# A change to a kernel

A Trainium2 kernel in Tile. Each change is traced through the code before it is run; then its result is given, and at the end why.

## The inputs

From the reference program:

~~~python
kernel_name = 'mk_perceiver_d4_seqx_r4_ac1f24'
~~~

The reference program's inputs, by name, type and shape:

~~~text
x: float32 [16, 64, 256]
ctx_768: float32 [16, 1024, 192]
mask_BxS2_bk0: bool [16, 1024]
L0_xattn_Wq: float32 [256, 256]
L0_xattn_Wk: float32 [256, 192]
L0_xattn_Wv: float32 [256, 192]
L0_xattn_Wo: float32 [256, 256]
L0_attn_ln_w: float32 [256]
L0_attn_ln_b: float32 [256]
L0_attn_in_proj_w: float32 [1288, 256]
L0_attn_conv_w: float32 [768, 4]
L0_attn_conv_b: float32 [768]
L0_attn_dt_bias: float32 [8]
L0_attn_A_log: float32 [8]
L0_attn_D: float32 [8]
L0_attn_norm_w: float32 [512]
L0_attn_out_proj_w: float32 [256, 512]
L0_ffn_gate_w: float32 [8, 256]
L0_ffn_up_w: float32 [8, 256, 256]
L0_ffn_up_b: float32 [8, 256]
L0_ffn_down_w: float32 [8, 256, 256]
L0_ffn_down_b: float32 [8, 256]
L0_ffn_sh_up_w: float32 [256, 256]
L0_ffn_sh_up_b: float32 [256]
L0_ffn_sh_down_w: float32 [256, 256]
L0_ffn_sh_down_b: float32 [256]
L1_xattn_Wq: float32 [256, 512]
L1_xattn_Wk: float32 [192, 512]
L1_xattn_Wv: float32 [192, 512]
L1_xattn_Wo: float32 [512, 256]
L1_xattn_bo: float32 [256]
L1_attn_norm_w: float32 [256]
L1_attn_in_proj_w: float32 [1024, 256]
L1_attn_in_proj_b: float32 [1024]
L1_attn_conv_w: float32 [512, 512, 4]
L1_attn_conv_b: float32 [512]
L1_attn_out_proj_w: float32 [256, 512]
L1_attn_out_proj_b: float32 [256]
L1_attn_A_log: float32 [512, 16]
L1_attn_D_param: float32 [512]
L1_attn_dt: float32 [512]
L1_attn_B_param: float32 [512, 16]
L1_attn_C_param: float32 [512, 16]
L1_ffn_gate_w: float32 [8, 256]
L1_ffn_w1: float32 [8, 256, 1024]
L1_ffn_b1: float32 [8, 1024]
L1_ffn_w2: float32 [8, 1024, 256]
L1_ffn_b2: float32 [8, 256]
L2_xattn_Wq: float32 [256, 512]
L2_xattn_Wk: float32 [192, 512]
L2_xattn_Wv: float32 [192, 512]
L2_xattn_Wo: float32 [512, 256]
L2_xattn_bo: float32 [256]
L2_attn_in_proj_w: float32 [1024, 256]
L2_attn_conv_w: float32 [512, 1, 4]
L2_attn_conv_b: float32 [512]
L2_attn_x_proj_w: float32 [48, 512]
L2_attn_dt_proj_w: float32 [512, 16]
L2_attn_dt_proj_b: float32 [512]
L2_attn_A_log: float32 [512, 16]
L2_attn_D: float32 [512]
L2_attn_norm_w: float32 [512]
L2_attn_out_proj_w: float32 [256, 512]
L2_ffn_gate_w: float32 [8, 256]
L2_ffn_correction_bias: float32 [8]
L2_ffn_Wg: float32 [8, 256, 128]
L2_ffn_Wu: float32 [8, 256, 128]
L2_ffn_Wd: float32 [8, 128, 256]
L2_ffn_Wg_s: float32 [256, 128]
L2_ffn_Wu_s: float32 [256, 128]
L2_ffn_Wd_s: float32 [128, 256]
L3_xattn_ln_x_g: float32 [192]
L3_xattn_ln_x_b: float32 [192]
L3_xattn_ln_l_g: float32 [256]
L3_xattn_ln_l_b: float32 [256]
L3_xattn_qn_g: float32 [64]
L3_xattn_kn_g: float32 [64]
L3_xattn_Wq: float32 [256, 256]
L3_xattn_Wkv: float32 [512, 192]
L3_xattn_Wlkv: float32 [512, 256]
L3_xattn_Wo: float32 [256, 256]
L3_xattn_bo: float32 [256]
L3_attn_Wq: float32 [256, 256]
L3_attn_Wk: float32 [256, 256]
L3_attn_Wv: float32 [256, 256]
L3_attn_Wo: float32 [256, 256]
L3_ffn_wg: float32 [256, 8]
L3_ffn_w1: float32 [8, 256, 1024]
L3_ffn_b1: float32 [8, 1024]
L3_ffn_w2: float32 [8, 1024, 256]
L3_ffn_b2: float32 [8, 256]
~~~

## The kernel

This version passes the check below. Parts that the changes do not touch are left out, as marked.

~~~python
from contextlib import ExitStack
import concourse.bass as bass
import concourse.tile as tile
from concourse import bass_utils, mybir
from concourse._compat import with_exitstack
from concourse.masks import make_identity
F32 = mybir.dt.float32
U8 = mybir.dt.uint8
AF = mybir.ActivationFunctionType
ALU = mybir.AluOpType
AX = mybir.AxisListType
PSUM = bass.MemoryType.PSUM
P = 128
B, TQ, D = 16, 64, 256
N = B * TQ
NT = N // P
S, C = 1024, 192
C1 = C - P
NKC = S // P
class Table:
    def __init__(self, *entries):
        self.at, self.n = {}, 0
        for name, width in entries:
            self.at[name] = (self.n, self.n + width)
            self.n += width
# ... lines 26 to 34 left out
    ("L3_xattn_ln_x_g", 2), ("L3_xattn_ln_x_b", 2), ("L3_xattn_ln_l_g", 2), ("L3_xattn_ln_l_b", 2),
    ("L3_xattn_qn_g", 1), ("L3_xattn_kn_g", 1),
    ("L3_ffn_b1", 64),
)
ROWS = Table(
    ("L0_ffn_sh_down_b", D), ("L1_xattn_bo", D), ("L1_attn_out_proj_b", D), ("L2_xattn_bo", D), ("L3_xattn_bo", D)
)
BCS = Table(("L0_attn_dt_bias", 8), ("L0_attn_A_log", 8), ("L0_attn_D", 8), ("L2_ffn_correction_bias", 8))
def bc(ap, axis, n):
    ap = ap.unsqueeze(axis)
# ... lines 45 to 50 stand in the diff
        self.set_order(False)
        nc = self.nc
        self.const = ctx.enter_context(tc.tile_pool(name="const", bufs=1))
        self.resid = ctx.enter_context(tc.tile_pool(name="resid", bufs=1))
        self.wpool = ctx.enter_context(tc.tile_pool(name="w", bufs=5))
        self.small = ctx.enter_context(tc.tile_pool(name="small", bufs=2))
        self.ident = self.const.tile([P, P], F32, name="ident")
        make_identity(nc, self.ident)
        self.ones = self.const.tile([P, P], F32, name="ones")
        nc.vector.memset(self.ones, 1.0)
        self.mhalf = self.const.tile([P, 64], F32, name="mhalf")
        nc.vector.memset(self.mhalf, -0.5)
        self.pcol = self.const.tile([P, COLS.n], F32, name="pcol")
        nc.scalar.dma_start(out=self.pcol, in_=a["pcol"])
        self.prow = self.const.tile([1, ROWS.n], F32, name="prow")
        nc.scalar.dma_start(out=self.prow, in_=a["prow"])
        self.pbc = self.const.tile([P, BCS.n], F32, name="pbc")
        nc.scalar.dma_start(out=self.pbc, in_=a["pbc"].to_broadcast([P, BCS.n]))
        self.downb = self.const.tile([8, 3, D], F32, name="downb")
        nc.scalar.dma_start(out=self.downb, in_=a["downb"])
        self.make_masks()
        self.X = self.resid.tile([P, NT, D], F32, name="X")
        self.xn = self.resid.tile([P, NT, D], F32, name="xn")
        self.xnT = self.resid.tile([P, 2, N], F32, name="xnT")
        self.rctx = self.resid.tile([P, B, NKC], F32, name="rctx")
# ... lines 76 to 98 left out
    def col(self, name, i=0, n=1, p=P):
        lo, hi = COLS.at[name]
        return self.pcol[:p, lo + i : lo + i + n]
    def cols(self, name):
        lo, hi = COLS.at[name]
        return self.pcol[:, lo:hi]
    def row(self, name):
        lo, hi = ROWS.at[name]
        return self.prow[:, lo:hi]
    def bcast(self, name):
        lo, hi = BCS.at[name]
        return self.pbc[:, lo:hi]
    def w(self, src, shape, name):
# ... lines 112 to 125 stand in the diff
        self.in_order(self.nc.tensor.transpose(out, in_, self.ident))
    def copy(self, i, out, in_):
        if i % 2 == 0:
            self.nc.vector.tensor_copy(out, in_)
        else:
            self.nc.scalar.copy(out, in_)
    def rsqrt(self, out, in_, scale, eps, n):
        nc = self.nc
        t = self.small.tile([P, 64], F32, tag="rs", name="rs")
# ... lines 135 to 141 stand in the diff
        rs = self.small.tile([P, NT], F32, tag="rstd", name="rstd")
# ... lines 143 to 149 stand in the diff
            )
    def to_T(self, dst, src, pool, tag, w=None, b=None):
        for g in range(2):
            for c in range(2):
                ps = pool.tile([P, 512], F32, tag=tag, name="psT")
                for k in range(4):
                    self.nc.tensor.transpose(
                        ps[:, k * P : (k + 1) * P], src[:, 4 * g + k, c * P : (c + 1) * P], self.ident
                    )
                out = dst[:, c, g * 512 : (g + 1) * 512]
                if w is None:
                    self.copy(c, out, ps)
                elif b is None:
                    self.nc.vector.tensor_scalar(out, ps, self.col(w, c), None, ALU.mult)
                else:
                    self.nc.vector.tensor_scalar(out, ps, self.col(w, c), self.col(b, c), ALU.mult, ALU.add)
    def xattn_pools(self, es, L):
        tc = self.tc
        return (
            es.enter_context(tc.tile_pool(name=f"{L}one", bufs=1)),
            es.enter_context(tc.tile_pool(name=f"{L}two", bufs=2)),
            es.enter_context(tc.tile_pool(name=f"{L}thr", bufs=3)),
            es.enter_context(tc.tile_pool(name=f"{L}ps_s", bufs=2, space=PSUM)),
            es.enter_context(tc.tile_pool(name=f"{L}ps_t", bufs=2, space=PSUM)),
            es.enter_context(tc.tile_pool(name=f"{L}ps_o", bufs=1, space=PSUM)),
        )
    def load_ctxT(self, pool, b):
        cT = pool.tile([P, S + 512], F32, tag="cT", name="cT")
        self.nc.sync.dma_start(out=cT, in_=self.a["ctxT"][b])
        return cT[:, :S], cT[:, S:]
    def ctx_sigma(self, b, cx):
        nc = self.nc
        st = self.small.tile([P, NKC, 6], F32, tag="st", name="st")
        mv = self.small.tile([P, NKC, 2], F32, tag="mv", name="mv")
        for j in range(NKC):
            nc.vector.bn_stats(st[:, j, :], cx[:, j, :])
            nc.vector.bn_aggr(mv[:, j, :], st[:, j, :])
        self.rsqrt(self.rctx[:, b, :], mv[:, :, 1], 1.0, 1e-5, NKC)
    def scores_exp(self, ps, pr, sm):
        nc = self.nc
        nm = self.small.tile([P, 1], F32, tag="nm", name="nm", bufs=4)
        nc.vector.tensor_reduce(nm, ps, AX.X, ALU.max, negate=True)
        nc.scalar.activation(pr, ps, AF.Exp, bias=nm, accum_out=sm)
    def transpose_keys(self, dst, pr, pool):
        for jh in range(2):
            pt = pool.tile([P, 512], F32, tag="t", name="pst")
            for j in range(4):
                jj = jh * 4 + j
                self.tr(pt[:, j * P : (j + 1) * P], pr[:, jj * P : (jj + 1) * P])
            self.copy(jh, dst[:, jh * 4 : jh * 4 + 4, :], pt.rearrange("p (j q) -> p j q", q=P))
    def xattn_direct(self, L):
        nc, tc, a = self.nc, self.tc, self.a
        H = 16
        wq = self.w(a[f"{L}_Wq"].rearrange("(k p) n -> p k n", p=P), [P, 2, D], "wq")
# ... lines 204 to 206 left out
        with ExitStack() as es:
            one = es.enter_context(tc.tile_pool(name=f"{L}one", bufs=1))
            two = es.enter_context(tc.tile_pool(name=f"{L}two", bufs=2))
            thr = es.enter_context(tc.tile_pool(name=f"{L}thr", bufs=3))
            ps_s = es.enter_context(tc.tile_pool(name=f"{L}ps_s", bufs=2, space=PSUM))
            ps_t = es.enter_context(tc.tile_pool(name=f"{L}ps_t", bufs=3, space=PSUM))
            ps_o = es.enter_context(tc.tile_pool(name=f"{L}ps_o", bufs=1, space=PSUM))
            own = one.tile([P, 2], F32, name="own")
            nc.vector.tensor_reduce(
                own, self.ident.rearrange("p (g h d) -> p h g d", h=2, d=16), AX.XY, ALU.add
# ... lines 217 to 219 left out
            nc.gpsimd.tensor_tensor(eye2, self.ident[:, :TQ], self.ident[:, TQ:], ALU.add)
            spread = one.tile([P, 2, P], F32, name="spread")
            nc.gpsimd.memset(spread, 0.0)
            for e in range(2):
                for h in range(2):
                    c0 = 32 * (2 * e + h)
                    nc.gpsimd.memset(spread[64 * h : 64 * h + 64, e, c0 : c0 + 32], 1.0)
            vs = []
            for i in range(2):
                v = one.tile([P, NKC, H, 32], F32, name=f"v{i}")
                nc.gpsimd.memset(v, 0.0)
                vs.append(v)
            self.layernorm(self.xn, self.X)
            self.to_T(self.xnT, self.xn, ps_t, "t")
            qb = one.tile([P, 2, B, 2, TQ], F32, name="qb")
            for g in range(2):
                for m in range(2):
                    ps = ps_t.tile([P, 512], F32, tag="t", name="psq")
                    for k in range(2):
                        self.mm(
                            ps, wq[:, k, m * P : (m + 1) * P], self.xnT[:, k, g * 512 : (g + 1) * 512], k == 0, k == 1
                        )
                    src = ps.rearrange("p (b q) -> p b q", q=TQ)
                    bs = slice(g * 8, g * 8 + 8)
                    nc.vector.tensor_scalar(qb[:, m, bs, 0, :], src, own[:, 0:1], None, ALU.mult)
                    nc.scalar.mul(qb[:, m, bs, 1, :], src, own[:, 1:2])
            ctxs, kTs, sums, os_ = {}, {}, {}, {}
            both = ps_o.tile([P, 2, 4, TQ], F32, name="o")
            def project(b, piece):
                if piece == 0:
                    ctxs[b] = self.load_ctxT(two, b)
                    kTs[b] = two.tile([P, 2, S], F32, tag="kT", name="kT")
                c0, c1 = ctxs[b]
                ps = [ps_t.tile([P, 512], F32, tag="t", name="psp") for _ in range(2)]
                if piece < 2:
                    ms = slice(piece * P, (piece + 1) * P)
                    for n in range(2):
                        self.mm(ps[n], wk[:, 0, ms], c0[:, n * 512 : (n + 1) * 512], True, False)
                    for n in range(2):
                        rows = slice(n * 64, (n + 1) * 64)
                        self.mm(ps[n], wk[rows, 1, ms], c1[rows, :], False, True)
                    for n in range(2):
                        nc.scalar.copy(kTs[b][:, piece, n * 512 : (n + 1) * 512], ps[n])
                else:
                    jh = piece - 2
                    v = vs[b % 2]
                    for n in range(2):
                        for i in range(2):
                            j = 4 * n + 2 * jh + i
                            self.mm(ps[n][:, i * D : (i + 1) * D], c0[:, j * P : (j + 1) * P], wv[:, 0, :], i == 0, False)
                    for i in range(2):
                        for n in range(2):
                            rows, jj = slice(n * 64, (n + 1) * 64), 2 * jh + i
                            self.mm(
                                ps[n][:, i * D : (i + 1) * D],
                                c1[rows, jj * P : (jj + 1) * P],
                                wv[rows, 1, :],
                                False,
                                i == 1,
                            )
                    for n in range(2):
                        j = 4 * n + 2 * jh
                        nc.vector.tensor_copy(
                            v[:, j : j + 2, :, :16], ps[n].rearrange("p (i h d) -> p i h d", i=2, d=16)
                        )
# ... lines 285 to 294 left out
            def exps(b, c, e, ps):
                if b not in sums:
                    sums[b] = two.tile([P, 2, 4], F32, tag="sums", name="sums")
                pr = thr.tile([P, S], F32, tag="pr", name="pr", bufs=4)
# ... lines 299 to 311 left out
            def divide(b):
                ri = two.tile([P, 2, 4], F32, tag="ri", name="ri")
                nc.vector.reciprocal(ri, sums[b])
                rd = two.tile([P, 2, 4, TQ], F32, tag="rd", name="rd")
                nc.gpsimd.tensor_tensor(
                    rd.rearrange("p e c q -> p (e c) q"),
                    bc(eye2, 1, 8),
                    bc(ri.rearrange("p e c -> p (e c)"), 2, TQ),
                    ALU.mult,
                )
                pb = ps_t.tile([P, 512], F32, tag="t", name="pb")
                for e in range(2):
                    self.mm(pb[:, : 4 * TQ], spread[:, e, :], rd[:, e], e == 0, e == 1)
                rb = two.tile([P, 4, TQ], F32, tag="rb", name="rb")
                nc.scalar.copy(rb, pb[:, : 4 * TQ].rearrange("p (c q) -> p c q", q=TQ))
                if b % 2 == 0:
                    os_[b // 2] = two.tile([P, 4, 2, TQ], F32, tag="oT", name="oT")
                nc.vector.tensor_tensor(os_[b // 2][:, :, b % 2, :], both[:, b % 2], rb, ALU.mult)
# ... lines 330 to 340 left out
            last = None
            for i, (b, c) in enumerate(steps):
# ... lines 343 to 346 left out
                pT = thr.tile([P, NKC, 2, P], F32, tag="pT", name="pT")
# ... lines 348 to 360 left out
                prs, last = nxt, (b, c, pT)
# ... lines 362 to 365 left out
    def xattn_folded(self, L):
        nc, tc, a = self.nc, self.tc, self.a
        H, DK = 8, 64
        wq = self.w(a[f"{L}_Wq"].rearrange("(k p) n -> p k n", p=P), [P, 2, 512], "wq")
# ... lines 370 to 374 left out
        with ExitStack() as es:
            one = es.enter_context(tc.tile_pool(name=f"{L}one", bufs=1))
            two = es.enter_context(tc.tile_pool(name=f"{L}two", bufs=2))
            thr = es.enter_context(tc.tile_pool(name=f"{L}thr", bufs=3))
            ps_s = es.enter_context(tc.tile_pool(name=f"{L}ps_s", bufs=2, space=PSUM))
            ps_t = es.enter_context(tc.tile_pool(name=f"{L}ps_t", bufs=2, space=PSUM))
# ... lines 381 to 384 left out
            qws, ctxs, cxs, sums, pTs, outs, ocs = {}, {}, {}, {}, {}, {}, {}
            def queries(g, m):
                if m == 0:
                    qws[g] = two.tile([P, 2, G, H, TQ], F32, tag="qw", name="qw", bufs=1)
                tok = slice(g * T, (g + 1) * T)
# ... lines 390 to 406 left out
            def load(b):
# ... lines 408 to 412 left out
                pTs[b] = two.tile([P, NKC, 512], F32, tag="pT", name="pT")
                sums[b] = two.tile([P, 4], F32, tag="sums", name="sums")
            def scores(b, r):
# ... lines 416 to 427 left out
                pr = thr.tile([P, S], F32, tag="pr", name="pr")
# ... lines 429 to 439 left out
            def diag(b):
                ri = two.tile([P, 4], F32, tag="ri", name="ri")
                nc.vector.reciprocal(ri, sums[b])
                rd = one.tile([P, 4, P], F32, tag="rd", name="rd")
                nc.gpsimd.tensor_tensor(rd, bc(self.ident, 1, 4), bc(ri, 2, P), ALU.mult)
                return rd
            def divide(b, rd):
                pb = ps_t.tile([P, 512], F32, tag="t", name="pb")
                self.mm(pb, self.ones, rd)
                rb = one.tile([P, 512], F32, tag="rb", name="rb")
                nc.scalar.copy(rb, pb)
                if b % G2 == 0:
                    ocs[b // G2] = one.tile([P, 2, H, T2], F32, tag="oc", name="oc")
                ts = slice(b % G2 * TQ, (b % G2 + 1) * TQ)
                for i, o in enumerate(outs[b]):
                    nc.vector.tensor_tensor(
                        ocs[b // G2][:, i, :, ts],
                        o.rearrange("p (h q) -> p h q", q=TQ),
                        rb.rearrange("p (h q) -> p h q", q=TQ),
                        ALU.mult,
                    )
            def output(g2):
                oc = ocs[g2]
                oT = one.tile([P, 4, T2], F32, tag="oT", name="oT")
# ... lines 464 to 487 left out
            pr = scores(0, 0)
# ... lines 489 to 512 left out
        nm = self.small.tile([P, 1], F32, tag="nm", name="nm", bufs=4)
        sm = self.small.tile([P, 1], F32, tag="sm", name="sm", bufs=4)
        ri = self.small.tile([P, 1], F32, tag="ri", name="ri", bufs=4)
        nc.vector.tensor_reduce(nm, ps, AX.X, ALU.max, negate=True)
        nc.scalar.activation(out, ps, AF.Exp, bias=nm, accum_out=sm)
        nc.vector.reciprocal(ri, sm)
        nc.vector.tensor_scalar(out, out, ri, None, ALU.mult)
    def mamba2(self):
        nc, tc, a = self.nc, self.tc, self.a
        L = "L0_attn"
        HD, NH = 64, 8
        w_in = a[f"{L}_in_proj_wT"].rearrange("(k p) n -> p k n", p=P)
        wx = self.w(w_in[:, :, 512:1280], [P, 2, 768], "wx")
# ... lines 526 to 528 left out
        with ExitStack() as es:
# ... lines 530 to 575 left out
            for t in range(NT):
# ... lines 577 to 591 left out
                m = two.tile([P, NH, P], F32, tag="mm", name="m")
# ... lines 593 to 608 left out
                sq = self.small.tile([P, 1], F32, tag="sq", name="sq")
                nc.scalar.activation(z, y, AF.Square, accum_out=sq)
                rs = self.small.tile([P, 1], F32, tag="rsy", name="rsy")
                self.rsqrt(rs, sq, 1.0 / 512, 1e-5, 1)
                pt = mid.tile([P, 512], F32, tag="m", name="pt")
# ... lines 614 to 619 left out
                po = mid.tile([P, 512], F32, tag="m", name="po")
# ... lines 621 to 633 left out
        nc.scalar.activation(l, l, AF.Exp, scale=-1.0)
# ... lines 635 to 647 left out
    def mamba_conv(self):
        nc, tc, a = self.nc, self.tc, self.a
        L = "L1_attn"
# ... lines 651 to 653 left out
        with ExitStack() as es:
# ... lines 655 to 690 left out
            sq = one.tile([P, NT], F32, name="sq")
            rs = one.tile([P, NT], F32, name="rs1")
# ... lines 693 to 744 left out
    def out_proj(self, oT, wo, pool, bias=None, rs=None):
# ... lines 746 to 758 left out
    def mamba1(self):
        nc, tc, a = self.nc, self.tc, self.a
        L = "L2_attn"
        NS, Q, TK, G = 16, 4, 256, 4
        w_in = self.w(a[f"{L}_in_proj_wT"].rearrange("(k p) n -> p k n", p=P), [P, 2, 1024], "w_in")
        wx = self.w(a[f"{L}_x_proj_wT"].rearrange("(k p) n -> p k n", p=P), [P, 4, 48], "wx")
        wdt = self.w(a[f"{L}_dt_proj_wT"], [NS, 512], "wdt")
        wo = self.w(a[f"{L}_out_proj_wT"].rearrange("(k p) n -> p k n", p=P), [P, 4, D], "wo")
        with ExitStack() as es:
# ... lines 768 to 835 left out
            for c in range(4):
# ... lines 837 to 848 left out
                for hf in range(2):
                    pt = mid.tile([P, 512], F32, tag="m", name="ptd")
# ... lines 851 to 859 left out
            ps_b = es.enter_context(tc.tile_pool(name=f"{L}ps_b", bufs=3, space=PSUM))
            ps_f = es.enter_context(tc.tile_pool(name=f"{L}ps_f", bufs=1, space=PSUM))
            sone = es.enter_context(tc.tile_pool(name=f"{L}sone", bufs=1))
# ... lines 863 to 865 left out
            for i in range(2):
                dA = sone.tile([P, 2, 2, G, P], F32, name=f"dA{i}")
                nc.gpsimd.memset(dA, 0.0)
                dAs.append(dA)
            unit = 0
            for q in range(Q):
                tq = slice(q * TK, (q + 1) * TK)
                py = ps_y.tile([P, 2, 2, TK], F32, tag="y", name="py")
                for g in range(NS // G):
                    pc = ps_c.tile([P, 2, G, P], F32, tag="c", name="pc")
                    dBT = []
                    for t in range(2):
                        tt = 2 * q + t
                        d = sthr.tile([P, G, 512], F32, tag="dBT", name="dBT")
                        for n in range(G):
                            nn = g * G + n
                            self.mm(pc[:, t, n, :], sel[:, nn, :], Cr[:, tt * P : (tt + 1) * P])
                            nc.gpsimd.tensor_scalar(d[:, n, :], duT[:, tt, :], Bt[:, tt, nn : nn + 1], None, ALU.mult)
                        dBT.append(d)
                    for cp in range(2):
# ... lines 886 to 888 left out
                        for ci in range(2):
                            c = 2 * cp + ci
                            src = dls[c][:, tq].rearrange("p (t b s) -> p t b s", t=2, b=2)[:, :, :, 1:]
                            for n in range(G):
                                nn = g * G + n
                                nc.scalar.activation(
                                    dA[:, ci, :, n, :].rearrange("p t (b s) -> p t b s", b=2)[:, :, :, 1:],
                                    src,
                                    AF.Exp,
                                    scale=wA[:, c, nn : nn + 1],
                                )
                            for t in range(2):
                                pb = ps_b.tile([P, G * P], F32, tag="b", name="pb")
                                for n in range(G):
                                    nc.tensor.transpose(
                                        pb[:, n * P : (n + 1) * P], dBT[t][:, n, c * P : (c + 1) * P], self.ident
                                    )
                                nc.vector.tensor_tensor_scan(
                                    h[:, ci, t].rearrange("p n s -> p (n s)"),
                                    dA[:, ci, t].rearrange("p n s -> p (n s)"),
                                    pb,
# ... lines 910 to 915 left out
                        for n in range(G):
                            self.mm(py[:, cp], self.ident, h[:, :, :, n, :], g == 0 and n == 0, False)
                yg = sone.tile([P, 4, TK], F32, tag="yg", name="yg")
                sq = sone.tile([P, 4, TK], F32, tag="sq", name="sqy")
# ... lines 920 to 922 left out
                nc.scalar.activation(sq, yg, AF.Square)
                pf = ps_f.tile([P, 512], F32, tag="f", name="pf")
                for t in range(2):
                    for c in range(4):
                        self.mm(pf[:, t : t + 1], sq[:, c, t * P : (t + 1) * P], self.ones[:, 0:1], c == 0, c == 3)
                rs = self.small.tile([P, 2], F32, tag="rs2", name="rs2")
                nc.vector.tensor_copy(rs, pf[:, 0:2])
                self.rsqrt(rs, rs, 1.0 / 512, 1e-8, 2)
                for t in range(2):
                    tt = 2 * q + t
                    po = ps_f.tile([P, 512], F32, tag="f", name="po")
                    for c in range(4):
                        self.mm(po[:, :D], yg[:, c, t * P : (t + 1) * P], wo[:, c, :], c == 0, c == 3)
                    nc.vector.scalar_tensor_tensor(
                        self.X[:, tt, :], po[:, :D], rs[:, t : t + 1], self.X[:, tt, :], ALU.mult, ALU.add
                    )
    def rms(self, x, pool, heads, bufs=1):
        nc = self.nc
        sq = pool.tile([P, heads, 64], F32, tag="sq", name="sq", bufs=bufs)
        rn = self.small.tile([P, heads], F32, tag="rn", name="rn")
        p, j, h, _ = x.shape
        nc.gpsimd.tensor_tensor(sq.rearrange("p (j h) d -> p j h d", j=j), x, x, ALU.mult)
        nc.vector.tensor_reduce(rn, sq, AX.X, ALU.add)
        nc.gpsimd.tensor_scalar(rn, rn, 1.0 / 64, 1e-16, ALU.mult, ALU.max)
        nc.gpsimd.tensor_tensor(rn, rn, self.mhalf[:, :heads], ALU.pow)
# ... lines 948 to 959 stand in the diff
            two = es.enter_context(tc.tile_pool(name=f"{L}two", bufs=2))
            dram = es.enter_context(tc.tile_pool(name=f"{L}dram", bufs=1, space=bass.MemoryType.DRAM))
            mid = es.enter_context(tc.tile_pool(name=f"{L}mid", bufs=5, space=PSUM))
            ps_s = es.enter_context(tc.tile_pool(name=f"{L}ps_s", bufs=1, space=PSUM))
            d_off = dram.tile([B, KEYS], F32, name="d_off")
            mask8 = two.tile([B, S], U8, tag="pr", name="mask8")
            nc.scalar.dma_start(out=mask8, in_=a["mask"])
            off = two.tile([B, S], F32, tag="pr", name="off")
            nc.vector.tensor_copy(off, mask8)
            nc.vector.tensor_scalar(off, off, 1.0, -1e30, ALU.subtract, ALU.mult)
            nc.sync.dma_start(out=d_off[:, :S], in_=off)
# ... lines 971 to 974 left out
            for i in range(2):
                for hh in range(2):
                    nc.sync.dma_start(out=halves[i, :, S + hh * 64 : S + hh * 64 + 64], in_=pad[:, (i + hh) % 2, :])
# ... lines 978 to 980 left out
            pb = mid.tile([P, 512], F32, tag="m", name="pbx")
            for k, n in enumerate((P, C1)):
                bk = one.tile([P, P], F32, name=f"bk{k}")
                nc.vector.tensor_scalar(bk, self.ones, self.col(f"{L}_ln_x_b", k), None, ALU.mult)
                self.mm(pb, bk[:n], wx[:n, k, :], k == 0, k == 1)
            nc.scalar.copy(bx, pb)
            for k in range(2):
                nc.vector.tensor_scalar(wx[:, k, :], wx[:, k, :], self.col(f"{L}_ln_x_g", k), None, ALU.mult)
            pm = mid.tile([P, 512], F32, tag="m", name="pmx")
            for k, n in enumerate((P, C1)):
# ... lines 991 to 1028 stand in the diff
            nc.gpsimd.memset(same, 0.0)
            for h in range(2):
                r = slice(h * 64, (h + 1) * 64)
                nc.gpsimd.memset(same[r, r], 1.0)
            oT = self.xn.rearrange("p t d -> p (t d)").rearrange("p (c n) -> p c n", c=2)
            kks, vvs = [], []
            for i in range(2):
                for lst, nm in ((kks, "kk"), (vvs, "vv")):
# ... lines 1037 to 1052 stand in the diff
                nc.sync.dma_start(out=offs[b], in_=d_off[b : b + 1, :].to_broadcast([P, KEYS]))
            def latents(b):
                own = slice(b % 2 * 64, b % 2 * 64 + 64)
                if b % 2 == 0:
                    pl = mid.tile([P, 512], F32, tag="m", name="pkl")
# ... lines 1058 to 1069 stand in the diff
                pp = [mid.tile([P, 512], F32, tag="m", name="pkv") for _ in range(2)]
                for n in range(2):
                    jj = 4 * n + j
                    self.mm(pp[n], c0[:, jj * P : (jj + 1) * P], wx[:, 0, :], True, False)
                for n in range(2):
                    r = slice(n * 64, (n + 1) * 64)
                    self.mm(pp[n], c1[r, j * P : (j + 1) * P], wx[r, 1, :], False, True)
# ... lines 1077 to 1083 stand in the diff
                            bx[:, i * D : (i + 1) * D],
# ... lines 1085 to 1104 stand in the diff
                ps = ps_s.tile([P, 3 * 512], F32, tag="s", name="pss")
                ql = qb[:, c, b].rearrange("p h q -> p (h q)")
                for n0 in range(0, KEYS, 512):
                    cols = slice(n0, min(n0 + 512, KEYS))
# ... lines 1109 to 1116 stand in the diff
                for j0 in range(0, KT, 4):
                    pt = mid.tile([P, 512], F32, tag="m", name="ptp")
# ... lines 1119 to 1125 stand in the diff
                    st["po"] = mid.tile([P, 512], F32, tag="m", name="po")
                for j in range(KT):
                    for h in range(2):
                        self.mm(
                            st["po"][h * 64 : (h + 1) * 64, c * TQ : (c + 1) * TQ],
                            vvs[b % 2][:, j, 2 * c + h, :],
                            pT[:, j, h * TQ : (h + 1) * TQ],
# ... lines 1133 to 1158 stand in the diff
                    load(b + 1)
# ... lines 1160 to 1179 stand in the diff
        nc, tc, a = self.nc, self.tc, self.a
        L = "L3_attn"
        H, HD = 16, 16
        wqk = self.wpool.tile([P, 2, 2, D], F32, tag="w", name="wqk")
        for i, n in enumerate(("Wq", "Wk")):
            nc.gpsimd.dma_start(out=wqk[:, :, i, :], in_=a[f"{L}_{n}"].rearrange("(k p) n -> p k n", p=P))
        wv = self.w(a[f"{L}_Wv"].rearrange("(k p) n -> p k n", p=P), [P, 2, D], "wv")
        wo = self.w(a[f"{L}_Wo"].rearrange("(k p) n -> p k n", p=P), [P, 4, D], "wo")
        with ExitStack() as es:
            one = es.enter_context(tc.tile_pool(name=f"{L}one", bufs=1))
# ... lines 1190 to 1198 left out
            for i in range(2):
                aug = one.tile([P, 2 * H, 32], F32, name=f"aug{i}")
                nc.gpsimd.memset(aug, 0.0)
                augs.append(aug)
                v = one.tile([P, H, 32], F32, name=f"v{i}")
                nc.gpsimd.memset(v, 0.0)
                vs.append(v)
            self.layernorm(self.xn, self.X)
            self.to_T(self.xnT, self.xn, mid, "m")
            for t in range(NT):
                tok = slice(t * P, (t + 1) * P)
                aug = augs[t % 2]
                ps = mid.tile([P, 512], F32, tag="m", name="pqk")
                for k in range(2):
                    self.mm(ps, self.xnT[:, k, tok], wqk[:, k], k == 0, k == 1)
                ps3 = ps.rearrange("p (h d) -> p h d", d=HD)
                m = two.tile([P, 2 * H], F32, tag="mean", name="m")
                nc.vector.tensor_reduce(m, ps3, AX.X, ALU.add)
                nc.vector.tensor_scalar(m, m, 1.0 / HD, None, ALU.mult)
                nc.vector.tensor_tensor(aug[:, :, :HD], ps3, bc(m, 2, HD), ALU.subtract)
                sq = two.tile([P, 2 * H, HD], F32, tag="sq", name="sq")
                nc.gpsimd.tensor_tensor(sq, aug[:, :, :HD], aug[:, :, :HD], ALU.mult)
                nc.vector.tensor_reduce(m, sq, AX.X, ALU.add)
                nc.vector.tensor_scalar(aug[:, :, HD], m, 1.0 / (HD - 1), None, ALU.mult)
                qb = two.tile([P, 4, 2, 4, TQ], F32, tag="qb", name="qb")
                ka = two.tile([P, 4, P], F32, tag="ka", name="ka")
                for i in range(2):
                    pt = mid.tile([P, 4, P], F32, tag="m", name="pt")
                    for c in range(4):
                        h = i * H + 4 * c
                        nc.tensor.transpose(pt[:, c, :], aug[:, h : h + 4, :].rearrange("p h d -> p (h d)"), self.ident)
                    if i == 1:
                        nc.scalar.copy(ka, pt)
                        continue
                    for c in range(4):
                        one_head = bc(bc(own, 2, TQ), 1, 2)
                        all_heads = bc(pt[:, c, :].rearrange("p (b q) -> p b q", q=TQ), 2, 4)
                        nc.vector.tensor_tensor(qb[:, c], all_heads, one_head, ALU.mult)
                v = vs[t % 2]
                pv = mid.tile([P, 512], F32, tag="m", name="pv")
                for k in range(2):
                    self.mm(pv[:, :D], self.xnT[:, k, tok], wv[:, k, :], k == 0, k == 1)
                nc.scalar.copy(v[:, :, :HD], pv[:, :D].rearrange("p (h d) -> p h d", d=HD))
                ps = ps_s.tile([P, 8, 2, TQ], F32, tag="s", name="pss")
                for g in range(8):
                    c, h = divmod(2 * g, 4)
                    for b in range(2):
                        ql = qb[:, c, b, h : h + 2, :].rearrange("p h q -> p (h q)")
                        self.mm(ps[:, g, b, :], ql, ka[:, c, b * TQ : (b + 1) * TQ])
                pr = two.tile([P, 8, 2, TQ], F32, tag="pr", name="pr")
                mx = two.tile([P, 8, 2], F32, tag="mx", name="mx")
                nc.vector.tensor_reduce(mx, ps, AX.X, ALU.max)
                nc.vector.tensor_tensor(pr, ps, bc(mx, 3, TQ), ALU.subtract)
                nc.scalar.activation(pr, pr, AF.Exp)
                nc.vector.tensor_reduce(mx, pr, AX.X, ALU.add)
                nc.vector.reciprocal(mx, mx)
                nc.gpsimd.tensor_tensor(pr, pr, bc(mx, 3, TQ), ALU.mult)
                pT = two.tile([P, 8, 2, TQ], F32, tag="pT", name="pT")
                for i in range(2):
                    pt = mid.tile([P, 4, 2, TQ], F32, tag="m", name="ptp")
                    for g in range(4):
                        nc.tensor.transpose(
                            pt[:, g].rearrange("p h q -> p (h q)"),
                            pr[:, 4 * i + g].rearrange("p b k -> p (b k)"),
                            self.ident,
                        )
                    self.copy(i, pT[:, 4 * i : 4 * i + 4], pt)
                oT = two.tile([P, 4, P], F32, tag="oT", name="oT")
                for b in range(2):
                    o = ps_o.tile([P, 4, TQ], F32, tag=f"o{b}", name=f"o{b}")
                    r = slice(b * 64, (b + 1) * 64)
# ... lines 1270 to 1278 left out
        ps = pool.tile([P, 512], F32, tag=tag, name="pgate")
# ... lines 1280 to 1308 left out
    def add_down_bias(self, comb, i, big, mid, pool, more=None):
# ... lines 1310 to 1313 left out
        cT = pool.tile([8, N], F32, name="combT")
        nc.vector.tensor_copy(cT, pc[:8, :])
        for t in range(NT):
            tok = slice(t * P, (t + 1) * P)
# ... lines 1318 to 1347 left out
    def moe_pools(self, es, L):
        tc = self.tc
        return (
            es.enter_context(tc.tile_pool(name=f"{L}one", bufs=1)),
            es.enter_context(tc.tile_pool(name=f"{L}two", bufs=2)),
            es.enter_context(tc.tile_pool(name=f"{L}big", bufs=2, space=PSUM)),
            es.enter_context(tc.tile_pool(name=f"{L}mid", bufs=4, space=PSUM)),
# ... lines 1355 to 1357 left out
        L = "L0_ffn"
# ... lines 1359 to 1403 left out
        L = "L1_ffn"
# ... lines 1405 to 1418 left out
    def ffn2(self):
        nc, a = self.nc, self.a
        L = "L2_ffn"
        NG, I = 4, P
        wg = self.w(a[f"{L}_gate_wT"].rearrange("(k p) n -> p k n", p=P), [P, 2, 8], "wg")
        with ExitStack() as es:
# ... lines 1425 to 1444 left out
            for e in range(-1, 8):
                src = [a[f"{L}_{k}_s"] if e < 0 else a[f"{L}_{k}"][e] for k in ("Wg", "Wu", "Wd")]
# ... lines 1447 to 1469 left out
        L = "L3_ffn"
# ... lines 1471 to 1482 left out
            before = one.tile([P, 2 * NT, 8], F32, name="before")
# ... lines 1484 to 1526 left out
    L = "L0_xattn"
# ... lines 1528 to 1531 left out
    for L in ("L1_xattn", "L2_xattn"):
# ... lines 1533 to 1536 left out
    L = "L0_attn"
    d[f"{L}_in_proj_wT"] = i[f"{L}_in_proj_w"].T
    d[f"{L}_out_proj_wT"] = i[f"{L}_out_proj_w"].T
    L = "L1_attn"
# ... lines 1541 to 1543 left out
    L = "L2_attn"
# ... lines 1545 to 1620 left out
~~~

## The check

Each version is built for the chip and then run in the instruction-level simulator with its race detector on. The run must end, and the outputs must be finite and agree with the reference within bounds. A version can fail by a data race, a semaphore race, a deadlock, NaN or inf, wrong values, a read of memory that it has not written, or a refusal by the build. The simulator fills memory that was never written with NaN and refuses most reads of bytes that still belong to an earlier tile. Tile gives a tile its slot at its first write; tiles of one tag take their slots in the order in which the code first writes them, while other ready work may be reordered; a deadlock over slots is found when the kernel is built. The race detector takes semaphore waits and drains, with what follows from them, as order. Queue order serves between TensorE's matmuls and transposes, except in the row-tile case below; on another engine it does not order a compute instruction's write after an earlier compute instruction's read, whatever the distance. It also counts as data races, when nothing orders them, two engines on one PSUM bank and 32-partition quadrant, reads included; two matmuls from different row tiles of one tiling mode into one bank and quadrant; and two Pool instructions in which different Q7 cores both read or both write the same 16 partitions, the cores being counted from each operand's start partition. A wait on an engine's compute instruction covers its earlier compute instructions. Most reads of SBUF or PSUM bytes last written under another tensor's name are refused, padding included.

## Change 1, to the kernel above

~~~diff
--- before.py
+++ after.py
@@ -45,6 +45,15 @@
     shape = list(ap.shape)
     shape[axis] = n
     return ap.to_broadcast(shape)
+class Queue:
+    def __init__(self, then, engine):
+        self.then, self.engine = then, engine
+    def __getattr__(self, op):
+        def call(*args, **kwargs):
+            ins = getattr(self.engine, op)(*args, **kwargs)
+            self.then(ins)
+            return ins
+        return call
 class Net:
     def __init__(self, ctx, tc, a):
         self.ctx, self.tc, self.nc, self.a = ctx, tc, tc.nc, a
@@ -112,14 +121,16 @@
         t = self.wpool.tile(shape, F32, tag="w", name=name)
         self.nc.gpsimd.dma_start(out=t, in_=src)
         return t
-    def in_order(self, ins):
+    def in_order(self, ins, engine="pe"):
         if self.ordered:
-            if self.last_pe is not None:
+            if engine in self.queued:
                 order = mybir.DependencyInfo(mybir.DependencyClass.NoSync, mybir.DependencyReason.DATA)
-                self.tc.add_manual_dep(ins.ins, self.last_pe, order, reason="in_order")
-            self.last_pe = ins.ins.name
+                self.tc.add_manual_dep(ins.ins, self.queued[engine], order, reason="in_order")
+            self.queued[engine] = ins.ins.name
     def set_order(self, on):
-        self.ordered, self.last_pe = on, None
+        self.ordered, self.queued = on, {}
+    def queue(self, name, engine):
+        return Queue(lambda ins: self.in_order(ins, name), engine)
     def mm(self, out, lhsT, rhs, start=True, stop=True):
         self.in_order(self.nc.tensor.matmul(out, lhsT=lhsT, rhs=rhs, start=start, stop=stop))
     def tr(self, out, in_):
@@ -135,7 +146,7 @@
         p = out.shape[0]
         nc.gpsimd.tensor_scalar(t[:p, :n], in_, scale, eps, ALU.mult, ALU.add)
         nc.gpsimd.tensor_tensor(out, t[:p, :n], self.mhalf[:p, :n], ALU.pow)
-    def layernorm(self, dst, src, eps=1e-5):
+    def layernorm(self, dst, src, eps=1e-5, twice=False):
         nc = self.nc
         st = self.small.tile([P, NT, 6], F32, tag="st", name="st")
         mv = self.small.tile([P, NT, 2], F32, tag="mv", name="mv")
@@ -143,7 +154,10 @@
         for t in range(NT):
             nc.vector.bn_stats(st[:, t, :], src[:, t, :])
             nc.vector.bn_aggr(mv[:, t, :], st[:, t, :])
-        self.rsqrt(rs, mv[:, :, 1], 1.0, eps, NT)
+        if twice:
+            self.rsqrt(rs, mv[:, :, 1], 1.0 + eps, eps * eps, NT)
+        else:
+            self.rsqrt(rs, mv[:, :, 1], 1.0, eps, NT)
         for t in range(NT):
             nc.vector.tensor_scalar(
                 dst[:, t, :], src[:, t, :], mv[:, t, 0:1], rs[:, t : t + 1], ALU.subtract, ALU.mult
@@ -948,12 +962,13 @@
         nc.vector.tensor_tensor(x, x, bc(rn.rearrange("p (j h) -> p j h", j=j), 3, 64), ALU.mult)
     def xattn3(self):
         nc, tc, a = self.nc, self.tc, self.a
+        dve, act = self.queue("dve", nc.vector), self.queue("act", nc.scalar)
         L = "L3_xattn"
         H, KT = 4, NKC + 1
         KEYS = KT * P
+        wx = self.w(a[f"{L}_WkvT"].rearrange("(k p) n -> p k n", p=P), [P, 2, 512], "wx")
         wq = self.w(a[f"{L}_WqT"].rearrange("(k p) n -> p k n", p=P), [P, 2, D], "wq")
         wl = self.w(a[f"{L}_WlkvT"].rearrange("(k p) n -> p k n", p=P), [P, 2, 512], "wl")
-        wx = self.w(a[f"{L}_WkvT"].rearrange("(k p) n -> p k n", p=P), [P, 2, 512], "wx")
         wo = self.w(a[f"{L}_WoT"].rearrange("(k p) n -> p k n", p=P), [P, 2, D], "wo")
         with ExitStack() as es:
             one = es.enter_context(tc.tile_pool(name=f"{L}one", bufs=1))
@@ -991,38 +1006,12 @@
                 self.mm(pm, mean[:n], wx[:n, k, :], k == 0, k == 1)
             for k in range(2):
                 nc.vector.tensor_tensor(wx[:, k, :], wx[:, k, :], pm, ALU.subtract)
-            self.layernorm(self.xn, self.X)
-            self.layernorm(self.xn, self.xn)
-            self.to_T(self.xnT, self.xn, mid, "m", f"{L}_ln_l_g", f"{L}_ln_l_b")
             gain = one.tile([P, 1], F32, name="gain")
             nc.vector.tensor_scalar(
                 gain, self.col(f"{L}_qn_g"), self.col(f"{L}_kn_g"), -(64**-0.5), ALU.mult, ALU.mult
             )
             qb = one.tile([P, 2, B, 2, TQ], F32, name="qb")
             nc.gpsimd.memset(qb, 0.0)
-            for t in range(NT):
-                ps = mid.tile([P, 512], F32, tag="m", name="psq")
-                for k in range(2):
-                    self.mm(ps[:, :D], self.xnT[:, k, t * P : (t + 1) * P], wq[:, k, :], k == 0, k == 1)
-                q = two.tile([P, 1, H, 64], F32, tag="q", name="q")
-                nc.scalar.copy(q, ps[:, :D].rearrange("p (j h d) -> p j h d", j=1, h=H))
-                self.rms(q, one, H)
-                pt = mid.tile([P, 512], F32, tag="m", name="ptq")
-                for c in range(2):
-                    nc.tensor.transpose(
-                        pt[:, c * P : (c + 1) * P],
-                        q[:, 0, 2 * c : 2 * c + 2, :].rearrange("p h d -> p (h d)"),
-                        self.ident,
-                    )
-                for h in range(2):
-                    r = slice(h * 64, (h + 1) * 64)
-                    nc.vector.tensor_scalar(
-                        qb[r, :, 2 * t : 2 * t + 2, h, :],
-                        pt[r, : 2 * P].rearrange("p (c b q) -> p c b q", c=2, b=2),
-                        gain[r],
-                        None,
-                        ALU.mult,
-                    )
             eye2 = one.tile([P, TQ], F32, name="eye2")
             nc.gpsimd.tensor_tensor(eye2, self.ident[:, :TQ], self.ident[:, TQ:], ALU.add)
             same = one.tile([P, P], F32, name="same")
@@ -1037,16 +1026,21 @@
                     x = one.tile([P, KT, H, 64], F32, name=f"{nm}{i}")
                     nc.gpsimd.memset(x[64 - 64 * i : 128 - 64 * i, NKC], 0.0)
                     lst.append(x)
-            ctxs, offs, kvl, st = {}, {}, {}, {}
-            def norm(x, n):
+            ctxs, offs, kvl, st, late = {}, {}, {}, {}, []
+            def square(x, n):
                 sq = two.tile([P, 2 * H, 64], F32, tag="sq", name="sq")
+                act.activation(sq[:, : n * H].rearrange("p (j h) d -> p j h d", j=n), x, AF.Square)
+                return x, n, sq
+            def roots(x, n, sq):
                 rn = self.small.tile([P, 2 * H], F32, tag="rnk", name="rnk", bufs=4)
                 r = rn[:, : n * H]
-                nc.scalar.activation(sq[:, : n * H].rearrange("p (j h) d -> p j h d", j=n), x, AF.Square)
-                nc.vector.tensor_reduce(r, sq[:, : n * H], AX.X, ALU.add)
+                dve.tensor_reduce(r, sq[:, : n * H], AX.X, ALU.add)
                 nc.gpsimd.tensor_scalar(r, r, 1.0 / 64, 1e-16, ALU.mult, ALU.max)
                 nc.gpsimd.tensor_tensor(r, r, self.mhalf[:, : n * H], ALU.pow)
-                nc.vector.tensor_tensor(x, x, bc(r.rearrange("p (j h) -> p j h", j=n), 3, 64), ALU.mult)
+                late.append((x, r.rearrange("p (j h) -> p j h", j=n)))
+            def scale():
+                x, r = late.pop(0)
+                dve.tensor_tensor(x, x, bc(r, 3, 64), ALU.mult)
             def load(b):
                 ctxs[b] = self.load_ctxT(two, b)
                 offs[b] = two.tile([P, KEYS], F32, tag="offb", name="offb")
@@ -1058,12 +1052,12 @@
                     for k in range(2):
                         self.mm(pl, self.xnT[:, k, b * TQ : b * TQ + P], wl[:, k, :], k == 0, k == 1)
                     kvl[0] = two.tile([P, 512], F32, tag="kvl", name="kvl")
-                    nc.scalar.copy(kvl[0], pl)
+                    act.copy(kvl[0], pl)
                 for i, dst in enumerate((kks[b % 2], vvs[b % 2])):
                     nc.gpsimd.tensor_copy(
                         dst[own, NKC].rearrange("p h d -> p (h d)"), kvl[0][own, i * D : (i + 1) * D]
                     )
-                norm(kks[b % 2][:, NKC : NKC + 1], 1)
+                return kks[b % 2][:, NKC : NKC + 1]
             def project(b, j):
                 c0, c1 = ctxs[b]
                 kk, vv = kks[b % 2], vvs[b % 2]
@@ -1077,7 +1071,7 @@
                 for i, dst in enumerate((kk, vv)):
                     for n in range(2):
                         jj = 4 * n + j
-                        nc.vector.scalar_tensor_tensor(
+                        dve.scalar_tensor_tensor(
                             dst[:, jj].rearrange("p h d -> p (h d)"),
                             pp[n][:, i * D : (i + 1) * D],
                             self.rctx[:, b, jj : jj + 1],
@@ -1085,20 +1079,30 @@
                             ALU.mult,
                             ALU.add,
                         )
-                norm(kk[:, j : j + 5 : 4], 2)
+                    if i == 0:
+                        s = square(kk[:, j : j + 5 : 4], 2)
+                return s
             def keys_T(b):
                 kk = kks[b % 2]
                 st["kT"] = kT = one.tile([P, 2, KEYS], F32, tag="kT", name="kT")
+                pts = [[mid.tile([P, 512], F32, tag="m", name="ptk") for _ in range(2)] for _ in range(2)]
+                last = mid.tile([P, 512], F32, tag="m", name="ptl")
+                def move(c, j):
+                    pt, at = (last, c) if j == NKC else (pts[c][j // 4], j % 4)
+                    self.tr(
+                        pt[:, at * P : (at + 1) * P], kk[:, j, 2 * c : 2 * c + 2, :].rearrange("p h d -> p (h d)")
+                    )
                 for c in range(2):
-                    for j0 in range(0, KT, 4):
-                        pt = mid.tile([P, 512], F32, tag="m", name="ptk")
-                        m = min(4, KT - j0)
-                        for j in range(m):
-                            self.tr(
-                                pt[:, j * P : (j + 1) * P],
-                                kk[:, j0 + j, 2 * c : 2 * c + 2, :].rearrange("p h d -> p (h d)"),
-                            )
-                        nc.scalar.copy(kT[:, c, j0 * P : (j0 + m) * P], pt[:, : m * P])
+                    for j in (0, 1, 2, 4, 5, 6):
+                        move(c, j)
+                for c in range(2):
+                    move(c, NKC)
+                act.copy(kT[:, :, S:], last[:, : 2 * P].rearrange("p (c k) -> p c k", c=2))
+                for c in range(2):
+                    for j in (3, 7):
+                        move(c, j)
+                        j0 = j // 4 * 4
+                        act.copy(kT[:, c, j0 * P : (j0 + 4) * P], pts[c][j // 4])
             def scores(b, c):
                 if c == 0:
                     st["sums"] = self.small.tile([P, 2], F32, tag="sums", name="sums")
@@ -1109,8 +1113,8 @@
                     self.mm(ps[:, cols], ql, st["kT"][:, c, cols])
                 pr = two.tile([P, KEYS], F32, tag="pr", name="pr")
                 nm = self.small.tile([P, 1], F32, tag="nm", name="nm", bufs=4)
-                nc.vector.tensor_tensor_reduce(pr, ps[:, :KEYS], offs[b], 1.0, 3e38, ALU.add, ALU.min, nm)
-                nc.scalar.activation(pr, pr, AF.Exp, bias=nm, scale=-1.0, accum_out=st["sums"][:, c : c + 1])
+                dve.tensor_tensor_reduce(pr, ps[:, :KEYS], offs[b], 1.0, 3e38, ALU.add, ALU.min, nm)
+                act.activation(pr, pr, AF.Exp, bias=nm, scale=-1.0, accum_out=st["sums"][:, c : c + 1])
                 return pr
             def probs_T(c, pr):
                 pT = two.tile([P, KT, P], F32, tag="pT", name="pT")
@@ -1119,7 +1123,11 @@
                     m = min(4, KT - j0)
                     for j in range(m):
                         self.tr(pt[:, j * P : (j + 1) * P], pr[:, (j0 + j) * P : (j0 + j + 1) * P])
-                    self.copy(1 - c * (j0 == 4), pT[:, j0 : j0 + m], pt[:, : m * P].rearrange("p (j q) -> p j q", q=P))
+                    src = pt[:, : m * P].rearrange("p (j q) -> p j q", q=P)
+                    if c == 1 and j0 == 4:
+                        dve.tensor_copy(pT[:, j0 : j0 + m], src)
+                    else:
+                        act.copy(pT[:, j0 : j0 + m], src)
                 return pT
             def values(b, c, pT):
                 if c == 0:
@@ -1133,26 +1141,55 @@
                             j == 0,
                             j == KT - 1,
                         )
-            def diag(b):
+            def diag():
                 ri = self.small.tile([P, 2], F32, tag="ri2", name="ri2")
-                nc.vector.reciprocal(ri, st["sums"])
+                dve.reciprocal(ri, st["sums"])
                 rd = two.tile([P, 2, TQ], F32, tag="rd", name="rd")
                 nc.gpsimd.tensor_tensor(rd, bc(eye2, 1, 2), bc(ri, 2, TQ), ALU.mult)
                 return rd
-            def divide(b, rd):
-                tok = slice(b * TQ, (b + 1) * TQ)
+            def spread(rd):
                 pb = mid.tile([P, 512], F32, tag="m", name="pb")
                 self.mm(pb[:, :P], same, rd)
                 rb = two.tile([P, 2, TQ], F32, tag="rb", name="rb")
-                nc.scalar.copy(rb, pb[:, :P].rearrange("p (c q) -> p c q", c=2))
-                nc.vector.tensor_tensor(
-                    oT[:, :, tok], st["po"][:, :P].rearrange("p (c q) -> p c q", c=2), rb, ALU.mult
-                )
+                act.copy(rb, pb[:, :P].rearrange("p (c q) -> p c q", c=2))
+                return rb
             self.set_order(True)
             load(0)
-            latents(0)
             for j in range(4):
-                project(0, j)
+                s = project(0, j)
+                if late:
+                    scale()
+                roots(*s)
+            scale()
+            self.layernorm(self.xn, self.X, twice=True)
+            self.to_T(self.xnT, self.xn, mid, "m", f"{L}_ln_l_g", f"{L}_ln_l_b")
+            q = self.xn.rearrange("p t (h d) -> p t h d", h=H)
+            for i in range(4):
+                ps = mid.tile([P, 512], F32, tag="m", name="psq")
+                for t in range(2):
+                    tt = 2 * i + t
+                    for k in range(2):
+                        self.mm(
+                            ps[:, t * D : (t + 1) * D], self.xnT[:, k, tt * P : (tt + 1) * P], wq[:, k, :], k == 0, k == 1
+                        )
+                act.copy(q[:, 2 * i : 2 * i + 2], ps.rearrange("p (t h d) -> p t h d", t=2, h=H))
+                roots(*square(q[:, 2 * i : 2 * i + 2], 2))
+            lat = square(latents(0), 1)
+            roots(*lat)
+            for i in range(4):
+                scale()
+                pt = mid.tile([P, 512], F32, tag="m", name="ptq")
+                for c in range(2):
+                    for t in range(2):
+                        self.tr(
+                            pt[:, (2 * c + t) * P : (2 * c + t + 1) * P],
+                            q[:, 2 * i + t, 2 * c : 2 * c + 2, :].rearrange("p h d -> p (h d)"),
+                        )
+                src = pt.rearrange("p (c b q) -> p c b q", c=2, b=4)
+                bs = slice(4 * i, 4 * i + 4)
+                dve.tensor_scalar(qb[:64, :, bs, 0, :], src[:64], gain[:64], None, ALU.mult)
+                act.mul(qb[64:, :, bs, 1, :], src[64:], gain[64:])
+            scale()
             for b in range(B):
                 more = b + 1 < B
                 if more:
@@ -1160,20 +1197,37 @@
                 keys_T(b)
                 pr0 = scores(b, 0)
                 if more:
-                    latents(b + 1)
-                    project(b + 1, 0)
+                    lat = latents(b + 1)
+                    s = project(b + 1, 0)
+                    lat = square(lat, 1)
+                    roots(*s)
+                    roots(*lat)
                 pr1 = scores(b, 1)
                 if more:
-                    project(b + 1, 1)
-                    project(b + 1, 2)
-                rd = diag(b)
+                    s = project(b + 1, 1)
+                    scale()
+                    scale()
+                    roots(*s)
+                    s = project(b + 1, 2)
+                rd = diag()
+                if more:
+                    roots(*s)
+                    scale()
                 pT0 = probs_T(0, pr0)
                 if more:
-                    project(b + 1, 3)
+                    s = project(b + 1, 3)
+                rb = spread(rd)
                 values(b, 0, pT0)
+                if more:
+                    scale()
+                    roots(*s)
                 pT1 = probs_T(1, pr1)
                 values(b, 1, pT1)
-                divide(b, rd)
+                dve.tensor_tensor(
+                    oT[:, :, b * TQ : (b + 1) * TQ], st["po"][:, :P].rearrange("p (c q) -> p c q", c=2), rb, ALU.mult
+                )
+                if more:
+                    scale()
             self.set_order(False)
             self.out_proj(oT, wo, mid, self.row(f"{L}_bo"))
     def attn3(self):
~~~

### Trace

1. The diff, hunk by hunk.
 - `Queue` is new. It forwards an engine call and hands the instruction to `in_order`.
 - `in_order` now keeps one chain per name in `self.queued` ("pe", "dve", "act"). `set_order` clears it.
 - `layernorm` gains `twice`, which changes the constants given to `rsqrt`.
 - `xattn3` makes the `dve` and `act` queues. The `wx` load moves ahead of `wq` in pool tag "w".
 - The double layernorm, `to_T` and the query loop leave their old place. The call of `rms` on its own "q" tile is gone.
 - `norm` is split into `square` (tag "sq", bufs 2), `roots` (tag "rnk", bufs 4) and `scale`, joined by the list `late`.
 - `latents` and `project` return work. Their evacuations of PSUM go through `act` and `dve`.
 - `keys_T` holds five "m" PSUM tiles at once.
 - `scores`, `probs_T`, `diag` and `spread` use the queues. `divide` is dissolved into the loop.
 - The prologue is rebuilt with queries in `self.xn`, and the steady loop spreads `square`, `roots` and `scale`.

2. Chains. `self.set_order(True)` stands before `load(0)`, so every later `dve.` or `act.` call after the first of its chain reaches `add_manual_dep(ins.ins, self.queued[engine], order, ...)`. That call holds each instruction behind the previous one of the same chain. Calls on `nc.vector`, `nc.scalar` and `nc.gpsimd` directly, including those in `layernorm` and `to_T`, stay outside. The scheduler may therefore not lift a `dve` call over an earlier one, even if the earlier one waits for a slot. Each tag whose release comes from a chained instruction needs a count.

3. `twice`. The first normalisation gives variance v/(v+eps). The two scales multiply to (v+eps)^-1/2 · (v/(v+eps)+eps)^-1/2 = (v + eps·v + eps²)^-1/2. The code gives `1.0 + eps` and `eps * eps`, which matches. The mean after the first pass is zero, so subtracting the first mean suffices.

4. Weights. The four tiles of tag "w" (`wx`, `wq`, `wl`, `wo`) fit in bufs=5, and each is still read under its own name. The new order only changes which load comes first.

5. Shapes of the new query path. `q` is `xn` seen as [128, 8, 4, 64]. The slice `2 * i : 2 * i + 2` is [128, 2, 4, 64], 512 values, equal to the `ps` bank. `square(..., 2)` writes `sq[:, :8]` viewed with j=2, and `r` is [128, 8] viewed as [128, 2, 4]. These agree. In `pt`, column block 2c+t holds two batches of 64, so "p (c b q)" with b=4 reads 2·4·64 = 512. With i=3, `bs` is 12 to 16, inside B=16. The destination `qb[64:, :, bs, 1, :]` is [64, 2, 4, 64]. PSUM is read by VectorE and ScalarE only, which is allowed.

6. Matmul groups in `psq`. For t=0, k=0 and k=1 run to the end before t=1 starts in the same bank. The second start clears only bits, and the first half is not accumulated again. The same holds for the transposes in `pt`.

7. `keys_T` and its five PSUM tiles. Is the pool large enough? `mid` has bufs=5 and `ps_s` has 3 banks, so 8 banks in all. First writes go to `pts[0][0]`, `pts[0][1]`, `pts[1][0]`, `pts[1][1]`, `last`. The fifth slot is freed by `dve.tensor_tensor(oT...)` on the previous `po`. That instruction precedes the `keys_T` transposes in code and waits for `values` and `rb`, which are earlier too. No instruction after the transposes is needed, so this closes.

8. Tag "sq", bufs 2. Each `act` Square is followed by its `dve.tensor_reduce` with at most one other Square between. In the steady loop `s = project(b + 1, 0)` and `lat = square(lat, 1)` hold two at once, then both `roots` run. For the first of them to get a slot, earlier reduces must be done, and those stand earlier in the chain. It closes.

9. Tag "rnk", bufs=4. Who takes and who frees a slot? `roots` creates a tile and first writes it by `dve.tensor_reduce(r, sq[...], AX.X, ALU.add)`. Its last reader is the `dve.tensor_tensor(x, x, bc(r, 3, 64), ALU.mult)` in `scale`.
 Projection loop:
 - j=0: `late` is empty, then roots gives 1.
 - j=1: scale gives 0, roots gives 1.
 - j=2 and j=3 are alike, and the final `scale()` gives 0.
 At most two tiles are live at a time, whether or not the old ones are released late.

10. The query loop next, same tag, with no `scale` inside:
 - i=0: `roots(*square(q[:, 0:2], 2))`, 1 live.
 - i=1: 2 live.
 - i=2: 3 live.
 - i=3: 4 live, all four slots taken.
 Then `lat = square(latents(0), 1)` and `roots(*lat)` ask for a fifth tile. The first `scale()` stands only in the following `for i in range(4):` loop. Does another instruction free one of the four? The tile of i=0 is read by its Pool multiply-and-max, by the Pool `pow`, and by the scale of `late[0]`. Its release depends on all accessors, so it waits for that scale.

11. Can the scale of i=0 go ahead of the fifth reduce? Without an order edge it could, since it reads only `q` and its own `r`. Here `self.queued["dve"]` is the name of the fifth `tensor_reduce` when `scale()` is traced, because nothing between `roots(*lat)` and `scale()` calls `dve`. The two instructions of `roots` on Pool are outside the chain. So the scale gets an edge onto the fifth reduce:
 - the fifth reduce waits for a slot of "rnk", freed by the scale of i=0;
 - the scale of i=0 waits, through the chain, for the fifth reduce.
 This is a cycle. It depends neither on data nor on schedule.

12. Is the fifth tile perhaps from another tag or pool? `self.small.tile([P, 2 * H], F32, tag="rnk", name="rnk", bufs=4)` is the only allocation in `roots`, and `n` changes only the slice. The `n=1` call for the latents takes a full tile of the same tag. The projection tiles are gone by then and give no spare slot beyond four. `late` has five entries, matched by the four `scale()` calls in the loop plus the one after it.

13. Steady loop, briefly. After `roots(*s)` and `roots(*lat)` `late` has 2, two scales give 0, roots gives 1, roots for piece 2 gives 1 or 2 around its scale, and the end of the body empties it. At `project(b+1, 2)` one entry stands, `roots` makes 2, `scale()` leaves 1, and the later `scale()` and `roots` leave 1 for the last scale. Never above 2, so the problem lies in the prologue alone.

14. Data order elsewhere. `oT` shares `self.xn` with `q`, but the transposes of `q` precede the first `oT` write and Tile tracks that overlap. `latents(0)` reads `self.xnT` after `to_T` wrote it. `qb` is zeroed by Pool before the strided writes. None of these fails ahead of the slot cycle.

15. Weighing. Operands, shapes, the arithmetic of `twice` and the PSUM count close. The one certain fault is the fifth live "rnk" tile behind a DVE order chain that puts its first write before the only release. It is met while slots are assigned, so the build should report a deadlock before any value is computed.

Verdict before the run: it deadlocks (chance of passing: 3 in 100).

### Result

The version deadlocked.

~~~text
DeadlockException: Deadlock detected!
Tile offb_16767 (needed by I-16768, InstDMACopy from kernel.py::1047) is waiting for a slot of tag 'offb' (without tag= or offset=, a tile's tag is its name) of pool 'L3_xattntwo' (bufs=2); all of that tag's slots are held by offb_16342, offb_16562.
Tile cT_16975 (needed by I-16976, InstDMACopy from kernel.py::192) is waiting for a slot of tag 'cT' (without tag= or offset=, a tile's tag is its name) of pool 'L3_xattntwo' (bufs=2); all of that tag's slots are held by cT_16560, cT_16765.
Tile wo_19844 (needed by I-19845, InstDMACopy from kernel.py::122) is waiting for a slot of tag 'w' of pool 'w' (bufs=5); all of that tag's slots are held by wl_16272, wo_16274, wqk_19839, wv_19842, wx_16268.
Tile rnk_16523 (needed by I-16524, InstTensorReduce from kernel.py::53) is waiting for a slot of tag 'rnk' (without tag= or offset=, a tile's tag is its name) of pool 'small' (bufs=4); all of that tag's slots are held by rnk_16474, rnk_16486, rnk_16498, rnk_16510.
If the tiles on a line above must be live at the same time, raise bufs= for their tag or give some of them another tag.
  line 1672, in kernel: nc = build(arrays)
  line 1666, in build: with tile.TileContext(nc) as tc:
~~~

## Trying a fix

Steps 10 and 11 found this: rnk_16523, wanted by I-16524, is the latents' fifth tile; rnk_16474, rnk_16486, rnk_16498 and rnk_16510 are the four query tiles. The repair supplies a fifth slot, which keeps the planned DVE order. The offb, cT and wo lines are likely consequences.

~~~diff
--- before.py
+++ after.py
@@ -1033,5 +1033,5 @@
                 return x, n, sq
             def roots(x, n, sq):
-                rn = self.small.tile([P, 2 * H], F32, tag="rnk", name="rnk", bufs=4)
+                rn = self.small.tile([P, 2 * H], F32, tag="rnk", name="rnk", bufs=5)
                 r = rn[:, : n * H]
                 dve.tensor_reduce(r, sq[:, : n * H], AX.X, ALU.add)
~~~

Four query tiles and one latent tile are the most that `late` ever holds, so the fifth reduce can run and the scales behind it follow. The slot adds 32 bytes of data per partition, before padding. Recounting "sq" and "m" in code order shows no second cycle. What remains is a fault hidden behind the deadlock, such as a race between Pool instructions in the regrouped `latents` and `roots`, or a value error. Chance of passing: 85 in 100.

The patched version passed the check.

The pass confirms the slot count, and that the `offb`, `cT` and `wo` waits were consequences; the patched version was not run on a chip. The patch cures the fault for the check. It keeps every queue and gives up 32 bytes per partition, before padding. Another place to mend is the prologue: one `scale()` ahead of `roots(*lat)`, with the one after the loop of `ptq` transposes removed, would keep four slots (not run).

## Why change 1 failed

The rule that decides is that a tile's first write must not need a slot when every instruction that could free one is ordered behind that same first write. The chain comes from `self.tc.add_manual_dep(ins.ins, self.queued[engine], order, reason="in_order")`, the held slots from the message. Before the change `norm` traced its own multiply before the next tile's reduce, and vector calls carried no chain, so four slots were enough.

On a chip. The build stops while the instructions are being ordered, so no program exists and nothing reaches a chip.

The trace in hindsight. The forecast of a deadlock was right, by the real cause. Steps 10, 11 and 12 decided it, and they hold.

Recounted, `late` holds at most 1 in the projection loop, 5 before the first query `scale()`, and 2 in the steady loop, as steps 9, 12 and 13 allow.

The patched version changes the `rnk` count alone, so its pass also bears out what steps 3, 7 and 8 concluded: the `twice` constants within the check's bounds, the five "m" tiles in `keys_T` and the two "sq" slots. No deciding step rested on left-out lines.

To carry over. Where an engine's instructions are chained in traced order and a tile's last reader stands away from its first write, whichever of the two a change brings in, count the tiles of that tag live before the first freeing reader, prologue included, and compare the count with `bufs`.
